# A change to a kernel

A Trainium2 kernel in raw Bass. Each change is traced through the code before it is run; then its result is given, and at the end why.

## The inputs

From the reference program:

~~~python
kernel_name = 'mk_decoder_preln_d1_seqx_r8_1f55f2'
~~~

The reference program's inputs, by name, type and shape:

~~~text
x: float32 [4, 256, 256]
ctx_512: float32 [4, 1601, 64]
L0_attn_wq: float32 [2048, 256]
L0_attn_wk: float32 [512, 256]
L0_attn_wv: float32 [512, 256]
L0_attn_wo: float32 [256, 2048]
L0_xattn_Wq: float32 [256, 256]
L0_xattn_Wkv_expand: float32 [512, 64]
L0_xattn_Wout: float32 [256, 256]
L0_ffn_w_gate: float32 [256, 1024]
L0_ffn_w_up: float32 [256, 1024]
L0_ffn_w_down: float32 [1024, 256]
~~~

## The kernel

This version passes the check below. Parts that the changes do not touch are left out, as marked.

~~~python
from contextlib import ExitStack
import numpy as np
import concourse.bass as bass
from concourse import mybir
ALU = mybir.AluOpType
ACT = mybir.ActivationFunctionType
AX = mybir.AxisListType
F32 = mybir.dt.float32
F32R = mybir.dt.float32r
BF16 = mybir.dt.bfloat16
P = 128
B, S, D = 4, 256, 256
KT = D // P
TT = S // P
H, KV, HD = 32, 8, 64
R = H // KV
HALF = HD // 2
WIN = 32
QB = 32
NQB = S // QB
WK = QB + WIN
PAIRS = KV // 2
GROUPS = KV // 4
QG = GROUPS * R
RG = QG + GROUPS
XH, XD, L = 16, 16, 64
HG = XH * XD // P
HPT = P // XD
XU0, XU1 = 4, 8
XU = XU0 + XU1
WCHUNKS = 8
RAW = 4
UNITS = NQB + XU
FF = 1024
FC = FF // (4 * P)
# ... lines 36 to 41 stand in the diff
OUT0_AT = 9
SPLITS = 5
# ... lines 44 to 50 stand in the diff
ORDER = [(u, None) for u in NEXT_USES] + [(u, b) for b in range(B) for u in USES
                                          if b + 1 < B or u not in NEXT_USES]
FFN_ORDER = [(u, b) for b in range(B) for u in FFN_USES]
def ring_use(name, b):
    if name in FFN_USES:
        n = FFN_ORDER.index((name, b))
# ... lines 57 to 65 stand in the diff
        def sb(name, shape, dt=F32):
            return es.enter_context(nc.sbuf_tensor(name, shape, dt))
        def sem(name):
            return es.enter_context(nc.semaphore(name))
        wqk_sb = sb("wqk_sb", [P, KT, RG, 2, P])
        wv_sb = sb("wv_sb", [P, KT, KV * HD])
        wo_sb = sb("wo_sb", [P, PAIRS, R, D])
        xwq_sb = sb("xwq_sb", [P, KT, D])
        xwk_sb = sb("xwk_sb", [L, D])
        xwv_sb = sb("xwv_sb", [L, D])
        xwo_sb = sb("xwo_sb", [P, HG, D])
        wgu_hi = sb("wgu_hi", [P, KT, 2, FC * 4, P], F32R)
        wgu_lo = sb("wgu_lo", [P, KT, 2, FC * 4, P], F32R)
        wd_sb = sb("wd_sb", [P, FC * 4, D])
        trig_sb = sb("trig_sb", [P, 2, S])
        mask_sb = sb("mask_sb", [P, 2 * WK + P], BF16)
# ... lines 82 to 88 stand in the diff
        x_res = sb("x_res", [P, TT, D])
        stats = sb("stats", [P, 3, TT, 6])
        moments = sb("moments", [P, 3, TT, 2])
        vareps = sb("vareps", [P, 3, TT])
        power = sb("power", [P, 1])
        rstd = sb("rstd", [P, 3, TT])
        xn = sb("xn", [P, TT, D])
# ... lines 96 to 107 stand in the diff
        inv = sb("inv", [P, ND, 8])
        pT = sb("pT", [P, 2, 512])
        ctx_sb = sb("ctx_sb", [L, S])
        k2T = sb("k2T", [P, HG, S])
        k2d = sb("k2d", [P, HG, HPT, S])
        v2z = sb("v2z", [P, TT, XH, 2 * XD])
        q2T = sb("q2T", [P, HG, S])
        o2T = q2T
        work = k2d[:].rearrange("p g h s -> p (g h) s")
        hidden = work[:, 0:4 * FC, :].rearrange("p (c j) s -> p c j s", c=FC)
# ... lines 118 to 121 left out
        ps = es.enter_context(nc.psum_tensor("ps", [P, 8, 512], F32))
        s_ident = sem("s_ident")
        s_trig = sem("s_trig")
        s_masks = sem("s_masks")
        s_wk = sem("s_wk")
        s_wq = [sem(f"s_wq{k}") for k in range(QG // 2)]
# ... lines 128 to 134 left out
        s_zero = sem("s_zero")
# ... lines 136 to 138 left out
        s_stats = sem("s_stats")
        s_mom = sem("s_mom")
        s_power = sem("s_power")
# ... lines 142 to 149 stand in the diff
        s_whi = sem("s_whi")
        s_wlo = sem("s_wlo")
        s_score = sem("s_score")
# ... lines 153 to 157 left out
        s_norm = sem("s_norm")
# ... lines 159 to 161 left out
        s_oT = sem("s_oT")
# ... lines 163 to 174 left out
        def half_banks(name, b):
            return bank(name, b).rearrange("p (t n) -> p t n", t=2)
        def quarter_banks(name, b):
            return bank(name, b).rearrange("p (t n) -> p t n", t=4)
        def wait_filled(eng, name, b):
            k, n = ring_use(name, b)
            eng.wait_ge(s_filled[k], n + 1)
        def wait_drained(eng, name, b):
            k, n = ring_use(name, b)
            eng.wait_ge(s_drained[k], n + 1)
        def before(b):
            return b - 1 if b else None
        def filled(name, b):
# ... lines 188 to 212 stand in the diff
            sp.dma_start(ident_sb[:], ident).then_inc(s_ident, 16)
# ... lines 214 to 224 stand in the diff
            sp.dma_start(x_res[:], load_x(0)).then_inc(s_xres, 16)
            sp.dma_start(wo_sb[:], wo).then_inc(s_wo, 16)
            sp.dma_start(xwq_sb[:], xwq).then_inc(s_xw, 16)
            sp.dma_start(xwo_sb[:], xwo).then_inc(s_xw, 16)
# ... lines 229 to 234 stand in the diff
            sp.dma_start(ctx_sb[:], ctxT[1]).then_inc(s_ctx, 16)
            for b in range(B):
                if b + 2 < B:
                    sp.wait_ge(s_xn, TT * (3 * b + 2))
                    sp.dma_start(x_ln[:], load_x(b + 2)).then_inc(s_xln, 16)
                if b == 0:
# ... lines 241 to 246 stand in the diff
                wait_drained(sp, "down", b)
                sp.dma_start(out[b].rearrange("(t p) d -> p t d", p=P), x_res[:]).then_inc(s_out, 16)
                if b + 1 < B:
                    sp.wait_ge(s_out, 16 * (b + 1))
                    sp.dma_start(x_res[:], load_x(b + 1)).then_inc(s_xres, 16)
            sp.wait_ge(s_out, 16 * B)
        @block.tensor
        def _(pe):
# ... lines 255 to 258 left out
            def transpose_norm(name, b, n):
                claim(name, b)
                o = half_banks(name, b)
                for t in range(TT):
                    mm = transpose_tile(o[:, :, t * P:(t + 1) * P], t, n)
                mm.then_inc(filled(name, b), 1)
            def transpose_tile(o, t, n):
                pe.wait_ge(s_xn, TT * (n - 1) + t + 1)
                for k in range(KT):
                    mm = pe.transpose(o[:, k, :], xn[:, t, k * P:(k + 1) * P], ident_sb[:])
                return mm
            def rope_group(name, b, g, halves=(0, 1)):
                if 0 in halves:
                    claim(name, b)
                o = half_banks(name, b)
                for half in halves:
                    for k in range(KT):
                        mm = pe.matmul(o[:, half, :], wqk_sb[:, k, g, half, :], xnT[:, 0, k, :],
                                       start=(k == 0), stop=(k == KT - 1))
                if 1 in halves:
                    mm.then_inc(filled(name, b), 1)
            def v_tile(name, b, t):
                claim(name, b)
                for k in range(KT):
                    mm = pe.matmul(bank(name, b), xnT[:, 0, k, t * P:(t + 1) * P], wv_sb[:, k, :],
                                   start=(k == 0), stop=(k == KT - 1))
                mm.then_inc(filled(name, b), 1)
            def unit_scores(b, i):
                u = UNITS * b + i
# ... lines 288 to 291 left out
                        pe.wait_ge(s_sub, NQB * b + i - 1)
                    else:
                        pe.wait_ge(s_exp, u - 1)
# ... lines 295 to 307 stand in the diff
                    j = i - NQB
                    if j == 0:
                        wait_drained(pe, "xq0", b)
# ... lines 311 to 321 left out
                    mm = pe.matmul(o, q2T[:, h0 // HPT, tile * P:(tile + 1) * P],
                                   k2d[:, h0 // HPT, h0 % HPT:h0 % HPT + n, 0:(tile + 1) * P],
                                   start=False, stop=True, skip_group_check=True)
                mm.then_inc(s_score, 1)
            def ffn_banks_free(b):
                for use in FFN_USES[-NF:]:
                    wait_drained(pe, use, b - 1)
            def unit_transpose(b, i):
                u = UNITS * b + i
                pe.wait_ge(s_norm, u + 1)
# ... lines 332 to 335 left out
                for c in range(4):
                    mm = pe.transpose(ps[:, BANK_PT + i % 2, c * P:(c + 1) * P],
                                      prob[:, i % ND, c * P:(c + 1) * P], ident_sb[:])
                mm.then_inc(s_tr, 1)
            def unit_values(b, i):
                u = UNITS * b + i
                pe.wait_ge(s_pT, u + 1)
# ... lines 343 to 355 stand in the diff
                    if j == 0:
                        wait_drained(pe, "xv", before(b))
                        pe.wait_ge(s_oT, NQB * (b + 1))
                    if j == XU0:
                        pe.wait_ge(s_o2T, TT * b + 1)
                    tile = 0 if j < XU0 else 1
                    h0 = j * 4 if tile == 0 else (j - XU0) * 2
                    for pair in range(2 - tile):
                        quad = (h0 + 2 * pair) % HPT // 2
                        o = ps[32 * quad:32 * quad + 32, BANK_O, :].rearrange("p (g s) -> p g s", g=HG)
                        n = 0
                        for h in range(2):
                            for kt in range(tile + 1):
                                c = (2 * pair + h) if tile == 0 else 2 * h + kt
                                mm = pe.matmul(o[:, h0 // HPT, tile * P:(tile + 1) * P],
                                               v2z[:, kt, h0 + 2 * pair + h, :], pT_i[:, c, :],
                                               start=(n == 0), stop=(n == 2 * (tile + 1) - 1))
                                n += 1
                mm.then_inc(s_av, 1)
            def window_out(b, t, pair):
                use = f"wo{t}"
                if pair == 0:
# ... lines 378 to 384 stand in the diff
                    mm.then_inc(filled(use, b), 1)
            def latent_kv(b, n):
                pe.wait_ge(s_ctx, 16 * n)
                claim("xk", b)
                for g in range(HG):
                    mm = pe.matmul(half_banks("xk", b)[:, g, :], xwk_sb[:, g * P:(g + 1) * P], ctx_sb[:],
                                   start=True, stop=True)
                mm.then_inc(filled("xk", b), 1)
                claim("xv", b)
                for t in range(TT):
                    mm = pe.matmul(half_banks("xv", b)[:, t, :], ctx_sb[:, t * P:(t + 1) * P], xwv_sb[:],
                                   start=True, stop=True)
                mm.then_inc(filled("xv", b), 1)
# ... lines 398 to 400 left out
            def cross_q(b, t):
                claim(f"xq{t}", b)
                wait_drained(pe, f"ln2{t}", b)
                for g in range(HG):
                    for k in range(KT):
                        mm = pe.matmul(quarter_banks(f"xq{t}", b)[:, g, :], xwq_sb[:, k, g * P:(g + 1) * P],
                                       xnT[:, 1, k, t * P:(t + 1) * P], start=(k == 0), stop=(k == KT - 1))
                mm.then_inc(filled(f"xq{t}", b), 1)
            def cross_out(b, t):
                pe.wait_ge(s_o2T, TT * b + t + 1)
                claim(f"out{t}", b)
                for g in range(HG):
                    mm = pe.matmul(half_banks(f"out{t}", b)[:, 0, :], o2T[:, g, t * P:(t + 1) * P],
                                   xwo_sb[:, g, :], start=(g == 0), stop=(g == HG - 1))
                mm.then_inc(filled(f"out{t}", b), 1)
            def gate_up(b, c, j):
                for w, name in enumerate(("gate", "up")):
                    use = f"{name}{c}{j}"
# ... lines 419 to 421 left out
                    for n, (wp, xp, k, m) in enumerate(by_hi + by_lo):
                        if xp is x3_lo and use == "gate00":
                            wait_drained(pe, "ln3", b)
                        mm = pe.matmul(half_banks(use, b)[:, m, :], wp[:, k, w, c * 4 + 2 * j + m, :],
                                       xp[:, k, :], start=(n == 0), stop=(xp is x3_lo and k == KT - 1),
                                       skip_group_check=True)
                    mm.then_inc(filled(use, b), 1)
            def down(b, c):
                if c == 0:
                    claim("down", b)
                for j in range(4):
                    pe.wait_ge(s_kept, 4 * (FC * b + c) + j + 1)
                    for t in range(TT):
                        mm = pe.matmul(half_banks("down", b)[:, t, :], hidden[:, c, j, t * P:(t + 1) * P],
                                       wd_sb[:, c * 4 + j, :], start=(c == 0 and t == 0 and j == 0),
                                       stop=(c == FC - 1 and j == 3), skip_group_check=True)
                if c == FC - 1:
                    mm.then_inc(filled("down", b), 1)
            def batch(b, more):
# ... lines 441 to 451 left out
                if more:
                    wait_drained(pe, "ln1", b)
                    v_tile("v0", b, 0)
# ... lines 455 to 457 left out
                        v_tile("v1", b, 1)
# ... lines 459 to 494 left out
                if b == 0:
                    pe.wait_ge(s_wlo, WCHUNKS)
# ... lines 497 to 509 left out
            transpose_norm("ln1", None, 1)
            wait_drained(pe, "ln1", None)
            pe.wait_ge(s_wk, 16 * GROUPS)
            rope_group("k0", None, QG)
# ... lines 514 to 524 stand in the diff
            pe.wait_ge(s_zero, 2)
            for i in range(HEAD):
                unit_scores(0, i)
# ... lines 528 to 530 left out
            for b in range(B):
                batch(b, b + 1 < B)
        @block.vector
        def _(dve):
            def row_moments(src, which, n, t, addend=None, b=None):
                m = TT * (n - 1) + t + 1
                if addend:
                    use = f"{addend}{t}"
                    wait_filled(dve, use, b)
                    dve.tensor_tensor(src[:, t, :], half_banks(use, b)[:, 0, :], src[:, t, :], ALU.add)\
                       .then_inc(drained(use, b), 1)
                    wait_drained(dve, use, b)
                dve.bn_stats(stats[:, which, t, :], src[:, t, :]).then_inc(s_stats, 1)
# ... lines 544 to 546 left out
                dve.tensor_scalar(vareps[:, which, t:t + 1], moments[:, which, t, 1:2], EPS, None,
                                  ALU.add).then_inc(s_var, 1)
            def normalise(src, which, n, t, prior=None):
                dve.wait_ge(s_rstd, TT * (n - 1) + t + 1)
                if prior:
# ... lines 552 to 585 stand in the diff
                u = UNITS * b + i
                g = unit_shape(i)["g"]
                src = ps[:, BANK_S + i % 2, :].rearrange("p (g k) -> p g k", g=g)
                dve.wait_ge(s_score, u + 1)
                if i >= NQB:
                    dve.tensor_reduce(mx[:, i % ND, 0:g], src, AX.X, ALU.max, negate=True).then_inc(s_max, 1)
                    return
                dve.tensor_reduce(mx[:, i % ND, 0:g], src, AX.X, ALU.max).then_inc(s_max, 1)
# ... lines 594 to 596 left out
                dve.tensor_tensor(prob[:, i % ND, :].rearrange("p (g k) -> p g k", g=g), src,
                                  mx[:, i % ND, 0:g].unsqueeze(2).broadcast_to([P, g, 512 // g]),
                                  ALU.subtract).then_inc(s_sub, 1)
            def unit_sum(b, i):
# ... lines 601 to 603 left out
                if i < NQB:
                    dve.tensor_reduce(total[:, i % ND, 0:g],
                                      prob[:, i % ND, :].rearrange("p (g k) -> p g k", g=g),
                                      AX.X, ALU.add).then_inc(s_sum, 1)
                    dve.wait_ge(s_sum, NQB * b + i + 1)
                if u >= ND:
                    dve.wait_ge(s_norm, u - ND + 1)
                dve.reciprocal(inv[:, i % ND, 0:g], total[:, i % ND, 0:g]).then_inc(s_inv, 1)
            def chunk_values(b, c, j):
                wait_filled(dve, f"up{c}{j}", b)
                wait_drained(dve, f"gate{c}{j}", b)
                h = hidden[:, c, 2 * j:2 * j + 2, :]
                dve.tensor_tensor(h, h, half_banks(f"up{c}{j}", b), ALU.mult)\
                   .then_inc(drained(f"up{c}{j}", b), 1)
            def sparsify(b, c):
# ... lines 619 to 628 left out
                dve.tensor_tensor(part[:, 3, :], b13, b03, ALU.add).then_inc(s_part, 1)
                dve.wait_ge(s_part, n)
                dve.tensor_tensor(wins[:, 0, :], part[:, 0, :], b01, ALU.add)
                dve.tensor_tensor(wins[:, 1, :], part[:, 1, :], b01, ALU.subtract)
                dve.tensor_tensor(wins[:, 2, :], b23, part[:, 2, :], ALU.subtract)
                dve.tensor_tensor(wins[:, 3, :], part[:, 3, :], b23, ALU.add).then_inc(s_wins, 1)
                dve.wait_ge(s_wins, n)
                for j, (op, least) in enumerate(((ALU.is_ge, 2.0), (ALU.is_ge, 1.0), (ALU.is_ge, 0.0),
                                                 (ALU.is_le, 1.0))):
                    dve.scalar_tensor_tensor(hidden[:, c, j, :], wins[:, j, :], least, hidden[:, c, j, :],
                                             op, ALU.mult).then_inc(s_kept, 1)
            def add_out(b):
# ... lines 641 to 650 stand in the diff
                        unit_max(b, i)
                    if i <= NQB:
                        unit_sum(b, i - 1)
                if more:
                    dve.wait_ge(s_xln, 16 * (b + 2))
                    for t in range(TT):
                        row_moments(x_ln, 0, 3 * b + 2, t)
                    for t in range(TT):
                        normalise(x_ln, 0, 3 * b + 2, t, ("ln3", b - 1) if b else ("ln1", None))
                dve.wait_ge(s_xres, 16 * (b + 1))
                n = 3 * b + (3 if more else 2)
# ... lines 662 to 698 stand in the diff
                for j in range(2):
                    chunk_values(b, 1, j)
                if more:
                    unit_max(b + 1, 0)
                sparsify(b, 1)
                if more:
                    for i in range(1, HEAD):
# ... lines 706 to 727 stand in the diff
            unit_max(0, 0)
            for i in range(1, HEAD):
                unit_max(0, i)
                unit_sum(0, i - 1)
            for b in range(B):
                batch(b, b + 1 < B)
        @block.gpsimd
        def _(pool):
            def inverse_root(which, n, tiles=range(TT)):
                for t in tiles:
# ... lines 738 to 765 stand in the diff
                pool.wait_ge(s_inv, u + 1)
                p = prob[:, i % ND, :].rearrange("p (g k) -> p g k", g=g)
                pool.tensor_tensor(p, p, inv[:, i % ND, 0:g].unsqueeze(2).broadcast_to([P, g, 512 // g]),
                                   ALU.mult).then_inc(s_norm, 1)
            def cross_keys(b, h):
                if h == 0:
                    wait_drained(pool, "xk", before(b))
                ins = pool.tensor_tensor(k2d[:, 1, h, :], k2T[:, 1, :],
                                         rowmask_sb[:, h:h + 1].broadcast_to([P, S]), ALU.mult)
                if h == HPT - 1:
                    ins.then_inc(s_k2v, 1)
            def split_weights(c):
# ... lines 778 to 789 stand in the diff
                if more:
                    inverse_root(0, 3 * b + 2)
                n = 3 * b + (3 if more else 2)
                inverse_root(1, n, (0,))
                if b == 0:
                    for c in range(SPLITS):
# ... lines 796 to 841 stand in the diff
        @block.scalar
        def _(act):
            def copy_norm(name, b, which):
                wait_filled(act, name, b)
                act.activation(xnT[:, which], half_banks(name, b), ACT.Copy)\
                   .then_inc(drained(name, b), 1)
# ... lines 848 to 853 stand in the diff
                    act.wait_ge(s_sub, NQB * b + i + 1)
                    act.activation(prob[:, i % ND, :], prob[:, i % ND, :], ACT.Exp, scale=HD ** -0.5)\
# ... lines 856 to 861 left out
                for h in range(g):
                    ins = act.activation(prob[:, i % ND, h * k:(h + 1) * k],
                                         ps[:, BANK_S + i % 2, h * k:(h + 1) * k], ACT.Exp,
                                         bias=mx[:, i % ND, h:h + 1], accum_out=total[:, i % ND, h:h + 1])
                ins.then_inc(s_exp, 1)
            def unit_pT(b, i):
                u = UNITS * b + i
                act.wait_ge(s_tr, u + 1)
                if u >= 2:
                    act.wait_ge(s_av, u - 1)
# ... lines 872 to 879 stand in the diff
                act.activation(o2T[:, :, tile], ps[:, BANK_O, :].rearrange("p (g s) -> p g s", g=HG)[:, :, tile],
                               ACT.Copy).then_inc(s_o2T, 1)
            def latent_kv(b):
                wait_filled(act, "xk", b)
                act.activation(k2T[:], half_banks("xk", b), ACT.Copy).then_inc(drained("xk", b), 1)
                wait_filled(act, "xv", b)
                src = half_banks("xv", b).rearrange("p t (h e d) -> p t h e d", h=XH // 2, e=2)
                for e in range(2):
                    for t in range(TT):
                        ins = act.activation(v2z[:, t, e::2, e * XD:(e + 1) * XD], src[:, t, :, e, :], ACT.Copy)
                ins.then_inc(drained("xv", b), 1)
            def cross_keys(b, h):
                if h == 0:
                    wait_drained(act, "xk", before(b))
                ins = act.activation(k2d[:, 0, h, :], k2T[:, 0, :], ACT.Copy, scale=rowmask_sb[:, h:h + 1])
                if h == HPT - 1:
                    ins.then_inc(s_k2a, 1)
            def round_weights(c):
                act.wait_ge(s_wraw[c % RAW], 16 * (c // RAW + 1))
                act.activation(hi_c[c], raw[:, c % RAW, :], ACT.Copy).then_inc(s_whi, 1)
            def gate(b, c, j):
                use = f"gate{c}{j}"
                wait_filled(act, use, b)
                act.activation(hidden[:, c, 2 * j:2 * j + 2, :], half_banks(use, b), ACT.Silu)\
                   .then_inc(drained(use, b), 1)
            def magnitudes(b, c, j):
                wait_drained(act, f"up{c}{j}", b)
# ... lines 907 to 910 left out
            def batch(b, more):
# ... lines 912 to 924 left out
                if more:
                    for t in range(TT):
                        v_copy(f"v{t}", b, t)
                if b == 0:
                    for c in range(RAW, WCHUNKS):
                        round_weights(c)
                for t in range(TT):
                    tile = slice(t * P, (t + 1) * P)
# ... lines 933 to 951 stand in the diff
                    for j in range(2):
                        magnitudes(b, c, j)
                if more:
                    unit_exp(b + 1, 0)
                    latent_kv(b)
                    for i in range(1, HEAD):
# ... lines 958 to 970 stand in the diff
                batch(b, b + 1 < B)
def constants():
    inv_freq = (1.0 / np.float32(10000.0) ** (np.arange(0, HD, 2, dtype=np.float32) / np.float32(HD)))
# ... lines 974 to 994 stand in the diff
    arrays = {
        "x": a(x),
        "ctxT": a(ctx_512)[:, :S].transpose(0, 2, 1),
        "wqk": by_k(np.concatenate([q, k], axis=1)),
        "wv": by_k(a(L0_attn_wv).T),
        "wo": a(L0_attn_wo).T.reshape(PAIRS, 2, R, HD, D).transpose(1, 3, 0, 2, 4).reshape(P, PAIRS, R, D),
        "xwq": by_k(a(L0_xattn_Wq).T),
        "xwk": a(L0_xattn_Wkv_expand)[:D].T,
        "xwv": a(L0_xattn_Wkv_expand)[D:].T,
        "xwo": by_k(a(L0_xattn_Wout).T),
        "wgu": np.stack([ffn(L0_ffn_w_gate), ffn(L0_ffn_w_up)], axis=2),
# ... lines 1006 to 1012 stand in the diff
        args[name] = nc.dram_tensor(f"in_{name}", v.shape, F32, kind="ExternalInput").ap()
    args["out"] = nc.dram_tensor("out_0", (B, S, D), F32, kind="ExternalOutput").ap()
# ... lines 1015 to 1017 left out
~~~

## The check

Each version is built for the chip and then run in the instruction-level simulator with its race detector on. The run must end, and the outputs must be finite and agree with the reference within bounds. A version can fail by a data race, a semaphore race, a deadlock, NaN or inf, wrong values, a read of memory that it has not written, or a refusal by the build. The simulator fills memory that was never written with NaN and refuses most reads of bytes that still belong to an earlier tile.

## Change 1, to the kernel above

~~~diff
--- before.py
+++ after.py
@@ -36,6 +36,7 @@
 EPS = 1e-5
 MASKED = -1.0e37
 LAG_T, LAG_V = 3, 4
+V_BLOCKS = 16 * 2 * 2 * (P // QB)
 ND = 4
 HEAD = 3
 X_FILL = {2: 2, 4: 3, 13: 4}
@@ -44,7 +45,7 @@
 BANK_S, BANK_PT, BANK_O, BANK_M = 0, 2, 4, 5
 NM = 3
 NF = 3
-NEXT_USES = ["ln1", "k0", "k1", "v0", "q0", "q1", "q2", "q3", "q4", "v1", "q5", "q6", "q7", "xk", "xv"]
+NEXT_USES = ["ln1", "k0", "k1", "v0", "v1", "q0", "q1", "q2", "q3", "q4", "q5", "q6", "q7", "xk", "xv"]
 USES = ["wo0", "ln1", "v0", "wo1", "v1", "k0", "ln20", "k1", "xq0", "q0", "ln21", "q1", "xq1", "q2", "q3",
         "out0", "q4", "q5", "out1", "q6", "q7", "ln3", "xk", "xv", "down"]
 FFN_USES = [f"{w}{c}{j}" for c in range(FC) for j in range(2) for w in ("gate", "up")]
@@ -57,9 +58,6 @@
         return NM + n % NF, n // NF
     n = ORDER.index((name, b))
     return n % NM, n // NM
-def pool_sums(n):
-    batches, m = divmod(n, RG)
-    return batches * (4 * GROUPS + 2 * QG) + (4 * m if m <= GROUPS else 4 * GROUPS + 2 * (m - GROUPS))
 def build(nc, x, ctxT, wqk, wv, wo, xwq, xwk, xwv, xwo, wgu, wd, trig, masks, ident, rowmask, out):
     es = ExitStack()
     with es:
@@ -82,7 +80,7 @@
         mask_f = sb("mask_f", [P, 2 * WK + P])
         ident_sb = sb("ident_sb", [P, P])
         ident_bf = sb("ident_bf", [P, P], BF16)
-        rowmask_sb = sb("rowmask_sb", [P, HPT])
+        rowmask_sb = sb("rowmask_sb", [P, HPT + 2])
         wcols = KT * 2 * FC * 4 * P // WCHUNKS
         raw = sb("raw", [P, RAW, wcols])
         x_ln = sb("x_ln", [P, TT, D])
@@ -96,12 +94,14 @@
         xnT = sb("xnT", [P, 2, KT, S])
         x3_hi = sb("x3_hi", [P, KT, S], F32R)
         x3_lo = sb("x3_lo", [P, KT, S], F32R)
-        rope = sb("rope", [P, 2, 2, 2, S])
-        qs = sb("qs", [P, PAIRS, S, R])
-        qs_rows = qs[:].rearrange("p c s r -> p c (s r)")
+        rope = sb("rope", [P, 2, 3, 2, S])
+        qs = sb("qs", [P, PAIRS, NQB, R, QB])
+        first_out = sb("first_out", [P, PAIRS, R, P])
+        second_out = qs[:, :, 0:NQB // TT].rearrange("p c u r s -> p c (u r s)").rearrange("p c (r n) -> p c r n", r=R)
+        window_o = [first_out[:], second_out]
         kd = sb("kd", [P, PAIRS, 2, WIN + S])
         v_sb = sb("v_sb", [P, TT, KV * HD])
-        vb = sb("vb", [P, NQB, PAIRS, 2 * HD])
+        vb = sb("vb", [P, P // QB, TT, PAIRS, 2 * HD])
         prob = sb("prob", [P, ND, 512])
         mx = sb("mx", [P, ND, 8])
         total = sb("total", [P, ND, 8])
@@ -142,8 +142,9 @@
         s_var = sem("s_var")
         s_rstd = sem("s_rstd")
         s_xn = sem("s_xn")
-        s_addP = sem("s_addP")
-        s_addV = sem("s_addV")
+        s_swap = sem("s_swap")
+        s_sums = sem("s_sums")
+        s_kd = sem("s_kd")
         s_vb = sem("s_vb")
         s_x3hi = sem("s_x3hi")
         s_wraw = [sem(f"s_wraw{k}") for k in range(RAW)]
@@ -188,25 +189,29 @@
             return s_filled[ring_use(name, b)[0]]
         def drained(name, b):
             return s_drained[ring_use(name, b)[0]]
+        def free_ring(eng, n):
+            if (n - 3) % RG < GROUPS:
+                eng.wait_ge(s_kd, GROUPS * ((n - 3) // RG) + (n - 3) % RG + 1)
+            else:
+                eng.wait_ge(s_sums, n - 2)
         flat = lambda w: w.rearrange("p k w c n -> p (k w c n)")
         wgu_c = [flat(wgu)[:, c * wcols:(c + 1) * wcols] for c in range(WCHUNKS)]
         hi_c = [flat(wgu_hi[:])[:, c * wcols:(c + 1) * wcols] for c in range(WCHUNKS)]
         lo_c = [flat(wgu_lo[:])[:, c * wcols:(c + 1) * wcols] for c in range(WCHUNKS)]
-        def v_blocks(eng, copy, b, q):
-            if q % (P // QB) == 0:
-                wait_drained(eng, f"v{q // (P // QB)}", b)
-            rows = slice(q % (P // QB) * QB, q % (P // QB) * QB + QB)
-            src = v_sb[rows, q // (P // QB), :].rearrange("p (c e d) -> p c e d", c=PAIRS, e=2)
-            for e in range(2):
-                for own in range(2 if q + 1 < NQB else 1):
-                    u = q + own
-                    to = 64 * e + WIN * (1 - own)
-                    ins = copy(vb[to:to + QB, u, :, e * HD:(e + 1) * HD], src[:, :, e, :])
-            if q == NQB - 1:
-                ins.then_inc(s_vb, 1)
         block = es.enter_context(nc.Block())
         @block.sync
         def _(sp):
+            def v_blocks(b):
+                for t in range(TT):
+                    wait_drained(sp, f"v{t}", b)
+                for j in range(P // QB):
+                    for own in range(2):
+                        at = (j + own) // (P // QB)
+                        for e in range(2):
+                            src = v_sb[j * QB:(j + 1) * QB, 0:TT - at, :].rearrange("p t (c e d) -> p (t c) e d", e=2, d=HD)
+                            to = 64 * e + WIN * (1 - own)
+                            dst = vb[to:to + QB, (j + own) % (P // QB), at:, :, e * HD:(e + 1) * HD]
+                            sp.dma_start(dst.rearrange("p t c d -> p (t c) d"), src[:, :, e, :]).then_inc(s_vb, 16)
             def load_x(b):
                 return x[b].rearrange("(t p) d -> p t d", p=P)
             sp.dma_start(x_ln[:], load_x(0)).then_inc(s_xln, 16)
@@ -214,11 +219,11 @@
             for g in (QG, QG + 1):
                 sp.dma_start(wqk_sb[:, :, g], wqk[:, :, g]).then_inc(s_wk, 16)
             sp.dma_start(trig_sb[:], trig).then_inc(s_trig, 16)
+            sp.dma_start(rowmask_sb[:], rowmask).then_inc(s_masks, 16)
             sp.dma_start(wv_sb[:], wv).then_inc(s_wv, 16)
             for g in range(0, QG, 2):
                 sp.dma_start(wqk_sb[:, :, g:g + 2], wqk[:, :, g:g + 2]).then_inc(s_wq[g // 2], 16)
             sp.dma_start(mask_f[:], masks).then_inc(s_masks, 16)
-            sp.dma_start(rowmask_sb[:], rowmask).then_inc(s_masks, 16)
             sp.dma_start(xwk_sb[:], xwk).then_inc(s_xkv, 16)
             sp.dma_start(xwv_sb[:], xwv).then_inc(s_xkv, 16)
             sp.dma_start(ctx_sb[:], ctxT[0]).then_inc(s_ctx, 16)
@@ -229,6 +234,8 @@
             for c in range(RAW):
                 sp.dma_start(raw[:, c, :], wgu_c[c]).then_inc(s_wraw[c], 16)
             sp.dma_start(wd_sb[:], wd).then_inc(s_wd, 16)
+            sp.wait_ge(s_zero, 2)
+            v_blocks(None)
             sp.wait_ge(s_xn, TT)
             sp.dma_start(x_ln[:], load_x(1)).then_inc(s_xln, 16)
             wait_filled(sp, "xv", None)
@@ -241,6 +248,8 @@
                     for c in range(RAW, WCHUNKS):
                         sp.wait_ge(s_wlo, c - RAW + 1)
                         sp.dma_start(raw[:, c % RAW, :], wgu_c[c]).then_inc(s_wraw[c % RAW], 16)
+                if b + 1 < B:
+                    v_blocks(b)
                 if b + 2 < B:
                     wait_filled(sp, "xv", b)
                     sp.dma_start(ctx_sb[:], ctxT[b + 2]).then_inc(s_ctx, 16)
@@ -295,13 +304,13 @@
                 o = ps[:, BANK_S + i % 2, :]
                 if i < NQB:
                     if i == 0:
-                        pe.wait_ge(s_addP, pool_sums(RG) * (b + 1))
-                        pe.wait_ge(s_addV, RG * (b + 1))
+                        pe.wait_ge(s_sums, RG * (b + 1))
+                        pe.wait_ge(s_kd, GROUPS * (b + 1))
                     at = 0 if i == 0 else WK
                     pe.matmul(o, ident_bf[:], mask_sb[:, at:at + WK].unsqueeze(1).broadcast_to([P, KV, WK]),
                               start=True, stop=False, skip_group_check=True)
                     for p in range(PAIRS):
-                        mm = pe.matmul(o[:, p * P:(p + 1) * P], qs_rows[:, p, i * P:(i + 1) * P],
+                        mm = pe.matmul(o[:, p * P:(p + 1) * P], qs[:, p, i].rearrange("p r s -> p (r s)"),
                                        kd[:, p, :, i * QB:i * QB + WK], start=False, stop=(p == PAIRS - 1),
                                        skip_group_check=True)
                 else:
@@ -343,13 +352,13 @@
                 pT_i = pT[:, i % 2, :].rearrange("p (c n) -> p c n", c=4)
                 if i < NQB:
                     if i == 0:
-                        pe.wait_ge(s_vb, b + 1)
+                        pe.wait_ge(s_vb, V_BLOCKS * (b + 1))
                         if b:
                             pe.wait_ge(s_o2T, TT * b)
                     else:
                         pe.wait_ge(s_oT, NQB * b + i)
                     for p in range(PAIRS):
-                        mm = pe.matmul(ps[:, BANK_O, p * P:(p + 1) * P], vb[:, i, p, :], pT_i[:, p, :],
+                        mm = pe.matmul(ps[:, BANK_O, p * P:(p + 1) * P], vb[:, i % (P // QB), i // (P // QB), p, :], pT_i[:, p, :],
                                        start=True, stop=True)
                 else:
                     j = i - NQB
@@ -378,7 +387,7 @@
                     claim(use, b)
                     pe.wait_ge(s_oT, NQB * b + NQB // TT * (t + 1))
                 for r in range(R):
-                    mm = pe.matmul(half_banks(use, b)[:, 0, :], qs[:, pair, t * P:(t + 1) * P, r],
+                    mm = pe.matmul(half_banks(use, b)[:, 0, :], window_o[t][:, pair, r, :],
                                    wo_sb[:, pair, r, :], start=(pair == 0 and r == 0),
                                    stop=(pair == PAIRS - 1 and r == R - 1))
                 if pair == PAIRS - 1:
@@ -514,11 +523,10 @@
             rope_group("k1", None, QG + 1)
             pe.wait_ge(s_wv, 16)
             v_tile("v0", None, 0)
+            v_tile("v1", None, 1)
             for g in range(QG):
                 pe.wait_ge(s_wq[g // 2], 16)
                 rope_group(f"q{g}", None, g)
-                if g == QG // 2:
-                    v_tile("v1", None, 1)
             pe.wait_ge(s_xkv, 16 * 2)
             latent_kv(None, 1)
             pe.wait_ge(s_cbf, 2)
@@ -552,34 +560,15 @@
                     wait_filled(dve, *prior)
                 dve.tensor_scalar(xn[:, t, :], src[:, t, :], moments[:, which, t, 0:1],
                                   rstd[:, which, t:t + 1], ALU.subtract, ALU.mult).then_inc(s_xn, 1)
-            def rope_group(name, b, g, n):
+            def rope_group(name, b, n):
                 wait_filled(dve, name, b)
                 if n > 2:
-                    dve.wait_ge(s_addP, pool_sums(n - 2))
+                    free_ring(dve, n)
                 src = half_banks(name, b)
-                ring = (n - 1) % 2
-                cos, sin = rope[:, ring, 0], rope[:, ring, 1]
-                for by, to in enumerate((cos, sin)):
-                    ins = dve.tensor_tensor(to, src, trig_sb[:, by:by + 1, :].broadcast_to([P, 2, S]), ALU.mult)
+                for by in range(2):
+                    ins = dve.tensor_tensor(rope[:, (n - 1) % 2, by], src,
+                                            trig_sb[:, by:by + 1, :].broadcast_to([P, 2, S]), ALU.mult)
                 ins.then_inc(drained(name, b), 1)
-            def rope_sums(name, b, g, n):
-                wait_drained(dve, name, b)
-                ring = (n - 1) % 2
-                cos, sin = rope[:, ring, 0], rope[:, ring, 1]
-                if g < QG:
-                    G, r = g // R, g % R
-                    for up in range(2):
-                        rows = slice(64 * up, 64 * up + 64)
-                        ins = dve.tensor_tensor(qs[64:128, 2 * G + up, :, r], cos[rows, 1, :], sin[rows, 0, :],
-                                                ALU.add)
-                else:
-                    G = g - QG
-                    for i in range(4):
-                        rows = slice(32 * i, 32 * i + 32)
-                        to = 64 + 32 * (i % 2)
-                        ins = dve.tensor_tensor(kd[to:to + 32, 2 * G + i // 2, i % 2, WIN:], cos[rows, 1, :],
-                                                sin[rows, 0, :], ALU.add)
-                ins.then_inc(s_addV, 1)
             def unit_shape(i):
                 return dict(g=8 if i < NQB else (4 if i - NQB < XU0 else 2))
             def unit_max(b, i):
@@ -641,10 +630,8 @@
                 wait_filled(dve, "down", b)
                 dve.tensor_tensor(x_res[:], half_banks("down", b), x_res[:], ALU.add)\
                    .then_inc(drained("down", b), 1)
-            def next_group(name, b, g, k):
-                n = RG * (b + 1) + k
-                rope_group(name, b, g, n)
-                rope_sums(name, b, g, n)
+            def next_group(name, b, k):
+                rope_group(name, b, RG * (b + 1) + k)
             def batch(b, more):
                 for i in range(HEAD, NQB + LAG_V):
                     if i < NQB:
@@ -662,37 +649,33 @@
                 for t in range(TT):
                     row_moments(x_res, 1, n, t, "wo", b)
                     normalise(x_res, 1, n, t, ("ln1", b) if more else ("ln3", b - 1))
-                    if t == 0 and more:
-                        for q in range(NQB):
-                            v_blocks(dve, dve.tensor_copy, b, q)
-                if more:
-                    next_group("k0", b, QG, 1)
-                    next_group("k1", b, QG + 1, 2)
+                if more:
+                    next_group("k0", b, 1)
+                    next_group("k1", b, 2)
                     for g in range(2):
-                        next_group(f"q{g}", b, g, 3 + g)
+                        next_group(f"q{g}", b, 3 + g)
                 for i in range(XU + LAG_V):
                     if i < XU:
                         unit_max(b, NQB + i)
                     if 1 <= i <= XU:
                         unit_sum(b, NQB + i - 1)
                     if i in X_FILL and more:
-                        next_group(f"q{X_FILL[i]}", b, X_FILL[i], 3 + X_FILL[i])
+                        next_group(f"q{X_FILL[i]}", b, 3 + X_FILL[i])
                     if i == OUT0_AT + 1:
                         row_moments(x_res, 2, n + 1, 0, "out", b)
                     if i == OUT0_AT + 2:
                         normalise(x_res, 2, n + 1, 0, ("ln21", b))
                 if more:
-                    next_group("q5", b, 5, 8)
+                    next_group("q5", b, 8)
                 row_moments(x_res, 2, n + 1, 1, "out", b)
                 normalise(x_res, 2, n + 1, 1)
                 if more:
-                    rope_group("q6", b, 6, RG * (b + 1) + 9)
+                    next_group("q6", b, 9)
                 dve.wait_ge(s_x3hi, b + 1)
                 dve.tensor_tensor(x3_lo[:], half_banks("ln3", b), x3_hi[:].bitcast(F32), ALU.subtract)\
                    .then_inc(drained("ln3", b), 1)
                 if more:
-                    rope_sums("q6", b, 6, RG * (b + 1) + 9)
-                    next_group("q7", b, 7, 10)
+                    next_group("q7", b, 10)
                 for j in range(2):
                     chunk_values(b, 0, j)
                 sparsify(b, 0)
@@ -706,22 +689,20 @@
                         unit_max(b + 1, i)
                         unit_sum(b + 1, i - 1)
                 add_out(b)
+            dve.memset(v2z[:], 0.0)
+            dve.memset(kd[:, :, :, 0:WIN], 0.0).then_inc(s_zero, 1)
             dve.wait_ge(s_xln, 16)
             for t in range(TT):
                 row_moments(x_ln, 0, 1, t)
             for t in range(TT):
                 normalise(x_ln, 0, 1, t)
-            dve.memset(v2z[:], 0.0).then_inc(s_zero, 1)
             dve.wait_ge(s_ident, 16)
             dve.tensor_copy(ident_bf[:], ident_sb[:]).then_inc(s_cbf, 1)
-            dve.wait_ge(s_zero, 2)
             dve.wait_ge(s_trig, 16)
             for g in range(GROUPS):
-                rope_group(f"k{g}", None, QG + g, g + 1)
-                rope_sums(f"k{g}", None, QG + g, g + 1)
+                rope_group(f"k{g}", None, g + 1)
             for g in range(QG):
-                rope_group(f"q{g}", None, g, GROUPS + g + 1)
-                rope_sums(f"q{g}", None, g, GROUPS + g + 1)
+                rope_group(f"q{g}", None, GROUPS + g + 1)
                 if g == QG // 2:
                     dve.wait_ge(s_masks, 32)
                     dve.tensor_copy(mask_sb[:], mask_f[:]).then_inc(s_cbf, 1)
@@ -738,28 +719,16 @@
                     pool.wait_ge(s_var, TT * (n - 1) + t + 1)
                     pool.tensor_tensor(rstd[:, which, t:t + 1], vareps[:, which, t:t + 1], power[:],
                                        ALU.pow).then_inc(s_rstd, 1)
-            def rope_sums(name, b, g, n):
-                wait_drained(pool, name, b)
-                ring = (n - 1) % 2
-                cos, sin = rope[:, ring, 0], rope[:, ring, 1]
-                done = pool_sums(n - 1)
+            def rope_sums(g, n):
+                pool.wait_ge(s_swap, n)
+                t = rope[:, (n - 1) % 2]
                 if g < QG:
-                    G, r = g // R, g % R
-                    for up in range(2):
-                        if done + up:
-                            pool.wait_ge(s_addP, done + up)
-                        rows = slice(64 * up, 64 * up + 64)
-                        pool.tensor_tensor(qs[0:64, 2 * G + up, :, r], cos[rows, 0, :], sin[rows, 1, :],
-                                           ALU.subtract).then_inc(s_addP, 1)
+                    to = qs[:, 2 * (g // R):2 * (g // R) + 2, :, g % R, :]
+                    cos, sin = (t[:, k].rearrange("p c (u s) -> p c u s", s=QB) for k in (0, 2))
                 else:
-                    G = g - QG
-                    for i in range(4):
-                        if done + i:
-                            pool.wait_ge(s_addP, done + i)
-                        rows = slice(32 * i, 32 * i + 32)
-                        to = 32 * (i % 2)
-                        pool.tensor_tensor(kd[to:to + 32, 2 * G + i // 2, i % 2, WIN:], cos[rows, 0, :],
-                                           sin[rows, 1, :], ALU.subtract).then_inc(s_addP, 1)
+                    to = cos = t[:, 0]
+                    sin = t[:, 2]
+                pool.tensor_tensor(to, cos, sin, ALU.add).then_inc(s_sums, 1)
             def unit_norm(b, i):
                 u = UNITS * b + i
                 g = 8 if i < NQB else (4 if i - NQB < XU0 else 2)
@@ -778,12 +747,9 @@
                 pool.wait_ge(s_whi, c + 1)
                 pool.tensor_tensor(lo_c[c], raw[:, c % RAW, :], hi_c[c].bitcast(F32), ALU.subtract)\
                     .then_inc(s_wlo, 1)
-            def next_group(name, b, g, k):
-                rope_sums(name, b, g, RG * (b + 1) + k)
-            def after_sums(b, k):
-                pool.wait_ge(s_addP, pool_sums(RG) * (b + 1) + pool_sums(k))
+            def next_group(b, g, k):
+                rope_sums(g, RG * (b + 1) + k)
             def batch(b, more):
-                after_sums(b, 0)
                 for i in range(NQB):
                     unit_norm(b, i)
                     cross_keys(b, i)
@@ -796,46 +762,33 @@
                         split_weights(c)
                 inverse_root(1, n, (1,))
                 if more:
-                    pool.wait_ge(s_rstd, TT * n)
-                    next_group("k0", b, QG, 1)
-                    next_group("k1", b, QG + 1, 2)
+                    next_group(b, QG, 1)
+                    next_group(b, QG + 1, 2)
                     for g in range(2):
-                        next_group(f"q{g}", b, g, 3 + g)
-                    after_sums(b, 4)
+                        next_group(b, g, 3 + g)
                 for i in range(XU + LAG_V):
                     if 1 <= i <= XU:
                         unit_norm(b, NQB + i - 1)
                     if i in X_FILL and more:
-                        pool.wait_ge(s_norm, UNITS * b + NQB + min(i, XU))
-                        g = X_FILL[i]
-                        next_group(f"q{g}", b, g, 3 + g)
-                        after_sums(b, 3 + g)
+                        next_group(b, X_FILL[i], 3 + X_FILL[i])
                     if i == OUT0_AT + 1:
                         inverse_root(2, n + 1, (0,))
                     if b == 0 and 0 <= i - LAG_V < WCHUNKS - SPLITS:
                         split_weights(SPLITS + i - LAG_V)
                 if more:
-                    pool.wait_ge(s_norm, UNITS * (b + 1))
-                    if b == 0:
-                        pool.wait_ge(s_wlo, WCHUNKS)
-                    pool.wait_ge(s_rstd, TT * n + 1)
-                    next_group("q5", b, 5, 8)
-                    after_sums(b, 8)
+                    next_group(b, 5, 8)
                 inverse_root(2, n + 1, (1,))
                 if more:
-                    pool.wait_ge(s_rstd, TT * (n + 1))
                     for g in range(6, QG):
-                        next_group(f"q{g}", b, g, 3 + g)
+                        next_group(b, g, 3 + g)
             pool.memset(power[:], -0.5).then_inc(s_power, 1)
+            pool.memset(vb[:], 0.0).then_inc(s_zero, 1)
             pool.wait_ge(s_power, 1)
             inverse_root(0, 1)
-            pool.memset(kd[:], 0.0)
-            pool.memset(vb[:], 0.0).then_inc(s_zero, 1)
-            pool.wait_ge(s_zero, 2)
             for g in range(GROUPS):
-                rope_sums(f"k{g}", None, QG + g, g + 1)
+                rope_sums(QG + g, g + 1)
             for g in range(QG):
-                rope_sums(f"q{g}", None, g, GROUPS + g + 1)
+                rope_sums(g, GROUPS + g + 1)
             pool.wait_ge(s_masks, 32)
             for b in range(B):
                 batch(b, b + 1 < B)
@@ -848,6 +801,22 @@
             def v_copy(name, b, t):
                 wait_filled(act, name, b)
                 act.activation(v_sb[:, t, :], bank(name, b), ACT.Copy).then_inc(drained(name, b), 1)
+            def swap(name, b, n):
+                wait_drained(act, name, b)
+                if n > 2:
+                    free_ring(act, n)
+                t = rope[:, (n - 1) % 2]
+                for at in (0, 64):
+                    ins = act.activation(t[at:at + 64, 2], t[64 - at:128 - at, 1], ACT.Copy)
+                ins.then_inc(s_swap, 1)
+            def keys(G, n):
+                act.wait_ge(s_sums, n)
+                for e in range(2):
+                    ins = act.activation(kd[:, 2 * G:2 * G + 2, e, WIN:], rope[:, (n - 1) % 2, 0], ACT.Copy,
+                                         scale=rowmask_sb[:, HPT + e:HPT + e + 1])
+                ins.then_inc(s_kd, 1)
+            def next_swap(name, b, k):
+                swap(name, b, RG * (b + 1) + k)
             def unit_exp(b, i):
                 u = UNITS * b + i
                 if i < NQB:
@@ -872,8 +841,10 @@
                 act.activation(pT[:, i % 2, :], ps[:, BANK_PT + i % 2, :], ACT.Copy).then_inc(s_pT, 1)
             def unit_out(b, i):
                 act.wait_ge(s_av, UNITS * b + i + 1)
-                act.activation(qs_rows[:, :, i * P:(i + 1) * P],
-                               ps[:, BANK_O, :].rearrange("p (c n) -> p c n", c=PAIRS), ACT.Copy).then_inc(s_oT, 1)
+                n = NQB // TT
+                act.activation(window_o[i // n][:, :, :, i % n * QB:(i % n + 1) * QB],
+                               ps[:, BANK_O, :].rearrange("p (c r s) -> p c r s", c=PAIRS, r=R), ACT.Copy)\
+                   .then_inc(s_oT, 1)
             def cross_outputs(b, t):
                 act.wait_ge(s_av, UNITS * b + NQB + (XU0, XU)[t])
                 tile = slice(t * P, (t + 1) * P)
@@ -933,19 +904,38 @@
                     wait_filled(act, f"ln2{t}", b)
                     act.activation(xnT[:, 1, :, tile], quarter_banks(f"ln2{t}", b)[:, 0:KT, :], ACT.Copy)\
                        .then_inc(drained(f"ln2{t}", b), 1)
+                    if more:
+                        if t == 0:
+                            next_swap("k0", b, 1)
+                        else:
+                            keys(1, RG * (b + 1) + 2)
                     wait_filled(act, f"xq{t}", b)
                     act.activation(q2T[:, :, tile], quarter_banks(f"xq{t}", b)[:, 0:HG, :], ACT.Copy,
                                    scale=XD ** -0.5).then_inc(drained(f"xq{t}", b), 1)
+                    if more and t == 0:
+                        next_swap("k1", b, 2)
+                        keys(0, RG * (b + 1) + 1)
+                if more:
+                    for g in range(2):
+                        next_swap(f"q{g}", b, 3 + g)
                 for i in range(XU + LAG_T):
                     if i >= LAG_T:
                         unit_pT(b, NQB + i - LAG_T)
                     if i < XU:
                         unit_exp(b, NQB + i)
+                    if i in X_FILL and more:
+                        next_swap(f"q{X_FILL[i]}", b, 3 + X_FILL[i])
                     if i == XU0 + LAG_V - 1:
                         cross_outputs(b, 0)
+                if more:
+                    next_swap("q5", b, 8)
                 cross_outputs(b, 1)
+                if more:
+                    next_swap("q6", b, 9)
                 wait_filled(act, "ln3", b)
                 act.activation(x3_hi[:], half_banks("ln3", b), ACT.Copy).then_inc(s_x3hi, 1)
+                if more:
+                    next_swap("q7", b, 10)
                 for c in range(FC):
                     for j in range(2):
                         gate(b, c, j)
@@ -958,13 +948,16 @@
                         unit_exp(b + 1, i)
                     wait_filled(act, "down", b)
             copy_norm("ln1", None, 0)
-            v_copy("v0", None, 0)
-            v_copy("v1", None, 1)
+            act.wait_ge(s_masks, 32)
+            for g in range(GROUPS):
+                swap(f"k{g}", None, g + 1)
+            for t in range(TT):
+                v_copy(f"v{t}", None, t)
+                keys(t, t + 1)
+            for g in range(QG):
+                swap(f"q{g}", None, GROUPS + g + 1)
             act.wait_ge(s_zero, 2)
-            for q in range(NQB):
-                v_blocks(act, act.copy, None, q)
             latent_kv(None)
-            act.wait_ge(s_masks, 32)
             for i in range(HEAD):
                 unit_exp(0, i)
             for b in range(B):
@@ -974,21 +967,24 @@
     angle = np.arange(S, dtype=np.float32)[:, None] * inv_freq.astype(np.float32)[None, :]
     cos, sin = np.cos(angle).T, np.sin(angle).T
     trig = np.tile(np.stack([cos, sin], axis=1), (4, 1, 1)).astype(np.float32)
+    trig[P // 2:, 1] *= -1
     q, k = np.arange(QB)[:, None], np.arange(WK)[None, :]
     hidden = (k > WIN + q) | (k < q)
     first = hidden | (k < WIN)
     later = np.arange(P)[None, :] > np.arange(P)[:, None]
-    masks = np.concatenate([np.repeat(first, R, 0), np.repeat(hidden, R, 0), later], axis=1)
+    masks = np.concatenate([np.tile(first, (R, 1)), np.tile(hidden, (R, 1)), later], axis=1)
     masks = np.where(masks, MASKED, 0.0).astype(np.float32)
-    rowmask = (np.arange(P)[:, None] // XD == np.arange(HPT)[None, :]).astype(np.float32)
+    heads = np.arange(P)[:, None] // XD == np.arange(HPT)[None, :]
+    of_pair = np.arange(P)[:, None] // QB % 2 == np.arange(2)[None, :]
+    rowmask = np.concatenate([heads, of_pair], axis=1).astype(np.float32)
     return trig, masks, np.eye(P, dtype=np.float32), rowmask
 def kernel(x, ctx_512, L0_attn_wq, L0_attn_wk, L0_attn_wv, L0_attn_wo, L0_xattn_Wq, L0_xattn_Wkv_expand,
            L0_xattn_Wout, L0_ffn_w_gate, L0_ffn_w_up, L0_ffn_w_down):
     import concourse.bacc as bacc
     from concourse.bass_utils import run_bass_kernel_spmd
     a = np.asarray
-    q = a(L0_attn_wq).reshape(GROUPS, 4, R, 2, HALF, D).transpose(5, 0, 2, 3, 1, 4).reshape(D, QG, 2, P)
-    k = a(L0_attn_wk).reshape(GROUPS, 4, 2, HALF, D).transpose(4, 0, 2, 1, 3).reshape(D, GROUPS, 2, P)
+    q = a(L0_attn_wq).reshape(GROUPS, 2, 2, R, 2, HALF, D).transpose(6, 0, 3, 1, 4, 2, 5).reshape(D, QG, 2, P)
+    k = a(L0_attn_wk).reshape(GROUPS, 2, 2, 2, HALF, D).transpose(5, 0, 1, 3, 2, 4).reshape(D, GROUPS, 2, P)
     by_k = lambda w: w.reshape(KT, P, *w.shape[1:]).swapaxes(0, 1)
     ffn = lambda w: by_k(a(w).reshape(D, FC, P, 4).transpose(0, 1, 3, 2).reshape(D, FC * 4, P))
     trig, masks, ident, rowmask = constants()
@@ -1006,7 +1002,7 @@
         "wd": a(L0_ffn_w_down).reshape(FC, P, 4, D).transpose(1, 0, 2, 3).reshape(P, FC * 4, D),
         "trig": trig, "masks": masks, "ident": ident, "rowmask": rowmask,
     }
-    nc = bacc.Bacc("TRN2", target_bir_lowering=False, num_devices=1)
+    nc = bacc.Bacc("TRN2", target_bir_lowering=False, num_devices=1, dynamic_dma_scratch_size=4096)
     args, feeds = {}, {}
     for name, v in arrays.items():
         feeds[f"in_{name}"] = np.ascontiguousarray(v)
~~~

### Trace

1. Hunks in order.
 - Constants: `V_BLOCKS = 16*2*2*4` = 256; `v1` moves behind `v0` in `NEXT_USES`; `pool_sums` goes.
 - Buffers: `rowmask_sb` gets 10 columns, `rope` a third plane, `qs` becomes [P,4,8,4,32]. `first_out` is new, `second_out` aliases `qs` units 0-3, and `vb` is [P,4,2,4,128].
 - Semaphores: `s_swap`, `s_sums`, `s_kd` replace `s_addP`, `s_addV`; `free_ring` is new.
 - SP: value blocks become DMAs, and the rowmask load moves earlier.
 - PE: new waits and views for scores, values and window output; prologue order of `v1`.
 - DVE: two products only; memsets moved; `v_blocks` gone.
 - Pool: one full add per group; self-waits around the sums gone.
 - ACT: `swap`, `keys`, new `unit_out` target.
 - Host: trig sign, mask tiling, weight permutation, scratch 4096.

2. Space. GROUPS=2, QG=8, RG=10, FC=2, HG=2, HPT=8. Bytes per partition: weights `wqk` through `wd` 88064. `trig`, masks, identities and rowmask: 2048+512+1024+512+256+40 = 4392, giving 92456. `raw` 8192 and `x_ln` 2048: 102696. `x_res` 2048, small statistics 244, `xn` 2048: 107036. `xnT`, `x3` pair 8192: 115228. `rope` 12288, `qs` 16384, `first_out` 8192: 152092. `kd` 9216, `v_sb` 4096, `vb` 16384, `prob` 8192: 189980. `mx`, `total`, `inv` 384, `pT` 4096, `ctx` 1024, `k2T` 2048, `k2d` 16384, `v2z` 4096, `q2T` 2048: 220060. Lines 118-121 are left out; `work` has 16 planes and `hidden` takes 8, while `part` and `wins` are buffers of their own, 2048 bytes each: 224156. The Trainium skill's SBUF page gives 224 KiB active less the DMA scratch; with 4096 reserved that is 225280. About 1 KiB remains: growth of 12296 is matched by 12288 freed.

3. Does the rope arithmetic agree with the weights? The q permutation gives axes D, (G,r), a, (half,e,hd). Partition = half*64+e*32+hd, and the second axis is the pair inside G. `trig[P // 2:, 1] *= -1` makes plane 1 equal x1·sin below 64 and -x2·sin above. `t[at:at + 64, 2]` copied from `t[64 - at:128 - at, 1]` gives -x2·sin in the lower half and x1·sin in the upper. The single `ALU.add` yields both rotations. `of_pair` is P//32%2 = e, so `keys` writes head e with zeros elsewhere. K uses the same partition order. Values agree.

4. Is every byte of `kd` written? `keys` covers all 128 partitions, two pairs, one e, columns WIN onward; G=0,1 and e=0,1 complete it. Columns 0:32 come from `dve.memset(kd[:, :, :, 0:WIN], 0.0).then_inc(s_zero, 1)`. PE waits `s_zero` 2 before scores. `v2z` is cleared by the preceding DVE memset; DVE is a strict FIFO, and ACT waits `s_zero` 2 before `latent_kv`. Closed.

5. Ring slots of `rope`. Group n uses slot (n-1)%2. For n=3, `(n - 3) % RG` = 0, so the wait is `s_kd` 1, which follows `keys(0,1)`. For n=5 the wait is `s_sums` 3, after pool read planes 0 and 2 of group 3. That add also needed `s_swap` 3, so ACT had read plane 1. For n=11 the wait is `s_sums` 9; for n=13 it is `s_kd` 2+0+1 = 3; for n=14, 4. All readers of a slot precede its rewrite. Pool adds in place for K with identical input and output patterns, and ACT reads after `s_sums` n.

6. Prologue order. PE issues ln1,k0,k1,v0,v1,q0...; the three-bank ring matches the edited list. ACT does ln1, swaps 1 and 2, v0, keys 0, v1, keys 1, then q swaps. v1 needs k0 drained by DVE, which has no slot wait for n=1. q0 needs k1 drained, n=2, likewise free. q1's bank needs v0 copied, which precedes any q swap on ACT. DVE q0 waits `s_kd` 1, reachable with v0 alone. No cycle. `s_masks` reaches 32 by two SP loads without waits ahead.

7. Can ACT deadlock in a batch (b=0)? After the v copies and weight rounding, ACT copies ln20 and runs swap k0. k0 is drained by DVE after tile 1 is normalised. That needs pool's second inverse root behind splits 0-4; split 4 needs ACT's fifth rounding, already issued. Next xq0 needs k0 drained and ln20 copied. swap k1 needs k1, whose bank needs v1 drained. keys 0 brings `s_kd` to 3, freeing DVE q0. ln21 needs k1 drained; keys 1 gives 4, freeing q1; xq1 needs q0 drained, which is now possible. swaps q0 and q1 follow. Closed.

8. Cross loop. At i=2, ACT waits for q2 drained after `unit_exp(NQB+2)`; DVE reaches q2 after max 2 and sum 1, and slot wait `s_sums` 13 is met by q0. At i=4, pT(0) and pT(1) are already out before swap q3. At i=13, pT(10) precedes swap q4, and the slot wait 15 is q2. PE's loop is left out; `LAG_T`, `LAG_V` fix the demand, and nothing PE needs at those trips sits behind the swap. Afterwards q5 precedes out1 in `USES`; q6 and q7 precede ln3. ACT's q7 swap waits for DVE's `x3_lo`, which needs only `s_x3hi`, incremented just before. No cycle.

9. Does `second_out` destroy live queries? `unit_out` for units 4-7 writes `qs` units 0-3, after values of unit 4, hence after scores 0-3 on PE. Units 4-7 of queries stay. The next batch's pool write to `qs` follows `s_swap`, drained q, and PE filling q0 after wo1 in `USES`; the TensorE page says matmuls complete in program order. `first_out` is read by wo0 before the next batch's values. Closed. Columns: `(c r s)` matches query order `p (r s)`, and `np.tile` gives mask row r*32+q.

10. Value DMAs. j=0..3, own=0,1, e=0,1 are 16 transfers, 16 each: 256. For j=3, own=1, `at`=1, so slot 0, t=1 takes source t=0: unit 4 from block 3; the block after 7 is dropped as before. Destination partitions are 64e+32(1-own) as before; `(t c)` merges because strides are 512 and 128. Unwritten blocks are zero from pool's memset, waited through `s_zero` on SP. PE waits the full 256(b+1). Batch b's rewrite waits for v0 and v1 drained; v1 follows wo1, which waits all eight `s_oT`. Old values are consumed, and old DMA reads of `v_sb` ended before PE passed `s_vb`.

11. Removed waits. Pool's self-waits guarded `s_addP`, `s_rstd`, `s_norm`, `s_wlo` and `s_zero` orderings; the new pool adds touch `rope` and `qs`, with cross-engine producers ordered by `s_swap`. The partitions map onto themselves, so no core reads another's output. `s_swap` and `s_sums` each have one incrementing engine and follow k0,k1,q0...q7. `kd` rewrites follow ACT's `unit_exp` of all window units, each behind `s_sub` and the scores.

12. Weighing. No fault was found. The riskiest access is the aliased `second_out`; the wo1-before-q0 order in `USES` closes it. Residual risk lies in omitted PE placement and the narrow space margin. Forecast: the version passes.

Verdict before the run: it passes the check (chance of passing: 83 in 100).

### Result

The version passed the check.

## Why change 1 passed

A near version deadlocked:

~~~text
DeadlockException: Deadlock detected!
simulate(): machine quiescent with 19 timeline(s) still parked — deadlock:
  core 0 I-128: parked on SemWait { wait: SyncWait { sync_type: semaphore, id: 120, ant_name: Some("s_filled2"), wait_mode: sem_ge_imm, wait_value: Some(13), wait_reg: None }, receive_overhead_ns: 0 }
  core 0 I-2787: parked on SemWait { wait: SyncWait { sync_type: semaphore, id: 138, ant_name: Some("s_kd"), wait_mode: sem_ge_imm, wait_value: Some(3), wait_reg: None }, receive_overhead_ns: 7 }
[cut]
~~~

From that version to this one:

~~~diff
--- before.py
+++ after.py
@@ -905,12 +905,16 @@
                     act.activation(xnT[:, 1, :, tile], quarter_banks(f"ln2{t}", b)[:, 0:KT, :], ACT.Copy)\
                        .then_inc(drained(f"ln2{t}", b), 1)
+                    if more:
+                        if t == 0:
+                            next_swap("k0", b, 1)
+                        else:
+                            keys(1, RG * (b + 1) + 2)
                     wait_filled(act, f"xq{t}", b)
-                    if more:
-                        next_swap(f"k{t}", b, 1 + t)
                     act.activation(q2T[:, :, tile], quarter_banks(f"xq{t}", b)[:, 0:HG, :], ACT.Copy,
                                    scale=XD ** -0.5).then_inc(drained(f"xq{t}", b), 1)
-                if more:
-                    for t in range(TT):
-                        keys(t, RG * (b + 1) + 1 + t)
+                    if more and t == 0:
+                        next_swap("k1", b, 2)
+                        keys(0, RG * (b + 1) + 1)
+                if more:
                     for g in range(2):
                         next_swap(f"q{g}", b, 3 + g)
~~~

The place that the near version broke is ACT's order around `keys(0, RG * (b + 1) + 1)`. In `USES` the run is `q0`, `ln21`, `q1`, `xq1`, and `NM = 3`, so `xq1` needs the bank that `q0` drains. DVE's `q0` is group 13, and `free_ring` makes it wait for `s_kd` 3: the prologue gives 2, `keys` of group 11 gives the third. This version issues swap `k1` and `keys(0, ...)` after the `xq0` copy, before ACT waits for `xq1`. `keys(1, ...)` follows the `ln21` copy, also before that wait.

The near version ran both `keys` calls after the loop over tiles, behind `wait_filled(act, f"xq{t}", b)` for `xq1`. That closes a circle: `keys` behind `xq1`, `xq1` behind drained `q0`, `q0` behind `s_kd` 3. The message prints a wait on `s_kd` of 3, which fits DVE at `q0`. The wait on `s_filled2` of 13 is likely SP's `wait_filled(sp, "xv", b)`: `xv` of batch 0 is entry 38 of `ORDER`, ring 2, use 12. It is a bystander.

The deciding rule, that a ring use waits for the drain three uses before it, is read from the code's `ring_use` and the order lists; the body of `claim`, which makes that wait, is left out. The passing run is a simulator result; no chip run is shown.

The trace in hindsight. The forecast was right. Step 7 decided it: it follows `k1`, `keys 0` to `s_kd` 3, `q0`, then `xq1`, which is the circle the near version closes. The recounted values hold: 220060 bytes up to `q2T`, `s_kd` 3 and 4, `s_sums` 13 and 15, 256 for `s_vb`. Step 8 rests on PE's left-out loop, and step 2 on left-out lines 118-121 for `part` and `wins`. Step 4 takes the `v2z` memset as complete from "DVE is a strict FIFO" together with the waited `s_zero` increment on the `kd` memset behind it. The result settles the space margin, PE's placement and the DMA view for the simulator. Step 12 ranked `second_out` as riskiest, while the near run broke at the `keys` order.

To carry over. When a producer of ring-freeing counts moves to an in-order engine, list the ring uses in allocation order, and check that each count is issued before that engine waits for a use whose bank depends on it.
